# A change to a kernel

A Trainium2 kernel in raw Bass. Each change is traced through the code before it is run; then its result is given, and at the end why.

## The inputs

The reference program's inputs, by name, type and shape:

~~~text
x: float32 [16, 128, 128]
cond_64: float32 [16, 64]
mask_BxS_bf1: bool [16, 128]
L0_cond_wt: float32 [8, 128]
L0_cond_wg: float32 [8, 64]
L0_cond_w_gate: float32 [8, 128, 64]
L0_cond_w_up: float32 [8, 128, 64]
L0_cond_w_down: float32 [8, 64, 128]
L0_cond_sw_gate: float32 [128, 128]
L0_cond_sw_up: float32 [128, 128]
L0_cond_sw_down: float32 [128, 128]
L1_cond_g_norm: float32 [128]
L1_cond_Wq: float32 [128, 1024]
L1_cond_Wkv: float32 [128, 128]
L1_cond_q_scale: float32 [64]
L1_cond_k_scale: float32 [64]
L1_cond_null_attn_bias: float32 [16]
L1_cond_w0: float32 [1, 128]
L1_cond_b0: float32 [128]
L1_cond_g0: float32 [128]
L1_cond_w1: float32 [128, 128]
L1_cond_b1: float32 [128]
L1_cond_g1: float32 [128]
L1_cond_w2: float32 [128, 16]
L1_cond_b2: float32 [16]
L1_cond_Wout: float32 [1024, 128]
L1_cond_g_out: float32 [128]
~~~

## The kernel

This version passes the check below. Parts that the changes do not touch are left out, as marked.

~~~python
from contextlib import ExitStack
import numpy as np
import concourse.bass as bass
from concourse import mybir
F32 = mybir.dt.float32
BF16 = mybir.dt.bfloat16
F16 = mybir.dt.float16
U8 = mybir.dt.uint8
ALU = mybir.AluOpType
ACT = mybir.ActivationFunctionType
AX = mybir.AxisListType
B, T, H = 16, 128, 128
E, M = 8, 64
NH, D = 16, 64
EC = E * M // 128
MC = EC + 1
GB = 4
NG = B // GB
GT = GB * T
HG = 4
HGS = NH // HG
PAIRS = NH // 2
LN_EPS = 1e-5
NEG = -1e30
NORM_MIN = 1e-12
NORM_SCALE = 256.0
SLOPE = 0.01
REL = 2 * T - 1
C_IDENT, C_RANK, C_POS = 0, 128, 128 + B * E
C_FLIP, C_NSEL = C_POS + 1, C_POS + 129
CONST = C_NSEL + PAIRS * NH
C_FIRST, C_LAST = slice(0, C_FLIP), slice(C_FLIP, CONST)
ROWS = 6 * H + 2 * NH + 3 * D
def head_view(ap, g):
    v = ap.rearrange("p (G i r) -> p G r i", G=NH // 8, r=2)
    return v[:, g // 2, g % 2, :]
def build(nc, a, out):
    ctx = ExitStack()
    with ctx:
        def sb(name, shape, dt=F32):
            return ctx.enter_context(nc.sbuf_tensor(name, shape, dt))
        def psum(name, shape, dt=F32):
            return ctx.enter_context(nc.psum_tensor(name, shape, dt))
        def sem(name):
            return ctx.enter_context(nc.semaphore(name))
# ... lines 46 to 120 left out
        qT = sb("qT", [128, PAIRS, T])
# ... lines 122 to 144 left out
        scratch = nc.dram_tensor("relbias_scratch", (NH, REL), F32, kind="Internal").ap()
# ... lines 146 to 159 left out
        m_gs = sem("m_gs")
        t_s, t_pT, t_av, t_q, t_kv, t_qT, t_kT, t_oT, t_anT, t_out = (sem(n) for n in (
            "t_s", "t_pT", "t_av", "t_q", "t_kv", "t_qT", "t_kT", "t_oT", "t_anT", "t_out"))
        c_exp, c_pT, c_q2, c_kv, c_kk, c_kT, c_qT, c_oT, c_anT, c_lnq, c_lno, c_out = (sem(n) for n in (
            "c_exp", "c_pT", "c_q2", "c_kv", "c_kk", "c_kT", "c_qT", "c_oT", "c_anT", "c_lnq", "c_lno", "c_out"))
        e_s, e_mx, e_nm, e_pl, e_dn, e_on, e_sq, e_ss, e_nq, e_qh, e_nl, e_st, e_var, e_no, e_mr = (
            sem(n) for n in ("e_s", "e_mx", "e_nm", "e_pl", "e_dn", "e_on", "e_sq", "e_ss", "e_nq", "e_qh", "e_nl",
                             "e_st", "e_var", "e_no", "e_mr"))
        settled = sem("settled")
        g_xn, g_bias, g_v, g_o = (sem(n) for n in ("g_xn", "g_bias", "g_v", "g_o"))
        block = ctx.enter_context(nc.Block())
        def settle(engine):
            engine.sem_inc(settled, 1)
        def live(m):
            return not isinstance(m, int) or 0 <= m < B
        def later(m):
            return not isinstance(m, int) or m > 0
        @block.sync
        def _(sp):
            def load(dst, src, s):
                sp.dma_start(dst, src).then_inc(s, 16)
# ... lines 181 to 216 left out
            def store(m):
                sp.wait_ge(g_o, 2 * m + 2)
                sp.dma_start(out[bass.ds(m, 1)].rearrange("o t h -> (o t) h"), ores[:]).then_inc(d_out, 16)
            with sp.Fori(0, B) as m:
                store(m)
            sp.wait_ge(d_out, 16 * B)
        L_ROUTE, L_POS, L_MOE, L_ATT = 16 * 3, 16 * 4, 16 * 7, 16 * 10
        GATE, UP = (bk[1], bk[2], bk[1], bk[2], bk[0]), (bk[3], bk[4], bk[3], bk[4], bq[:, 1, :])
        CB, Y = bk[5], bq[:, 0, :]
        @block.tensor
        def _(pe):
# ... lines 228 to 232 left out
            def logits(g):
                pe.wait_ge(one["a_xT"], g + 1)
                for b in range(g * GB, (g + 1) * GB):
                    last = mm(bk[5][:, b * E:(b + 1) * E], xT[:, b * T:(b + 1) * T], wtT[:], start=False,
                              stop=(b == B - 1), skip_group_check=True)
                if g == NG - 1:
                    last.then_inc(one["p_lg"], 1)
            pe.wait_ge(one["v_wt"], 3)
            mm(bk[0][0:B, 64:64 + E], condT[:], wgT[:], start=True, stop=True).then_inc(one["p_gl"], 1)
            for g in range(NG):
# ... lines 243 to 246 left out
                if g == 0:
                    pe.wait_ge(one["v_gld"], 1)
                    pe.wait_ge(one["v_ones"], 1)
                    mm(bk[5][:, 0:B * E], ones[0:B, :], gl[:].rearrange("p b e -> p (b e)"), start=True, stop=False,
                       skip_group_check=True)
                else:
                    logits(g - 1)
            logits(NG - 1)
# ... lines 255 to 259 left out
            def gate_up(q, c):
                x_q = xT[:, bass.ds(q * GT, GT)]
                first = isinstance(q, int) and q == 0
                if c in (2, 3):
                    read = MC * q + c - 1
                elif not first:
                    read = MC * q if c == EC else MC * q - 2 + c
                if c in (2, 3) or not first:
                    pe.wait_ge(m_lk, read)
                mm(GATE[c][:], wg[:, c, :], x_q, start=True, stop=True).then_inc(m_gate, 1)
                if c in (2, 3) or not first:
                    pe.wait_ge(m_hu, read)
                mm(UP[c][:], wu[:, c, :], x_q, start=True, stop=True).then_inc(m_up, 1)
            def coefficients(q, c):
                if c > 0 or not isinstance(q, int) or q > 0:
                    pe.wait_ge(m_h, EC * q + c)
                settle(pe)
                mm(CB[:], esel[:, c, :], cT[:, bass.ds(q * GT, GT)], start=True, stop=True).then_inc(m_cb, 1)
            def down(q, c):
                if c < EC:
                    pe.wait_ge(m_h, EC * q + c + 1)
                else:
                    pe.wait_ge(m_hu, MC * q + MC)
                if c == 0:
                    if not isinstance(q, int) or q > 0:
                        pe.wait_ge(m_x1, q)
                    mm(Y, zrow[:, 0:128], zrow[:], start=True, stop=False, skip_group_check=True)
# ... lines 287 to 311 left out
                    pe.wait_ge(one["a_fro"], 1)
                    mm(bq[:, 1, 0:1], ones[:], fro[:, 1:2], start=True, stop=True).then_inc(one["p_fro"], 1)
                if c == 4:
                    pe.wait_ge(one["v_relT"], 2)
                    pe.wait_ge(one["v_fro"], 1)
                gate_up(0, c)
                if c < EC:
                    coefficients(0, c)
                down(0, c - 2)
            with pe.Fori(1, NG) as q:
                for c in range(MC):
                    gate_up(q, c)
                    if c < EC:
                        coefficients(q, c)
                    if c >= 2:
                        down(q, c - 2)
                    else:
                        down(q - 1, c + 3)
            down(NG - 1, 3)
            down(NG - 1, 4)
            SB, PTB, OB, MB, XB = (bk[0], bk[1]), bk[2], bk[3], bk[4], bk[5]
            def scores(m, g):
                if not live(m):
                    return
                pe.wait_ge(c_qT, 2 * m + 1 + g // 2)
                pe.wait_ge(c_kT, m + 1)
                if later(m) or g >= 2:
                    pe.wait_ge(e_s, 4 * m + g - 1)
                half = slice(D * (g % 2), D * (g % 2) + D)
                for i in range(HG):
                    last = mm(SB[g % 2][:, i * T:(i + 1) * T], qT[half, HG * (g // 2) + i, :], kT[half, :],
                              start=True, stop=True)
                last.then_inc(t_s, 1)
            def probs_T(m, g):
                if not live(m):
                    return
                pe.wait_ge(c_exp, 4 * m + g + 1)
                if later(m) or g >= 1:
                    pe.wait_ge(e_pl, 4 * m + g)
                for i in range(HG):
                    last = tr(PTB[:, i * T:(i + 1) * T], pr[:, g % 2, i, :], ident)
                last.then_inc(t_pT, 1)
            def values(m, g):
                if not live(m):
                    return
                pe.wait_ge(e_pl, 4 * m + g + 1)
                pe.wait_ge(g_v, 2 * m + 2)
                if later(m) or g >= 1:
                    pe.wait_ge(e_on, 4 * m + g)
                for i in range(HG):
                    o = OB[:, i * (D + 1):(i + 1) * (D + 1)]
                    mm(o, pTh[:, g % 2, i, :], vaug[:, 0, :], start=True, stop=False)
                    mm(o, pTh[:, g % 2, i, :], vaug[:, 1, :], start=False, stop=False)
                    last = mm(o, pTl[:, g % 2, i, :], vaug[:, 0, :], start=False, stop=True)
                last.then_inc(t_av, 1)
            def queries(m, half):
                if not live(m):
                    return
                pe.wait_ge(g_xn, m + 1)
                if later(m):
                    pe.wait_ge(c_qT, 2 * m - 1 + half)
                mm(bq[:, half, :], xnb[:], wq[:, half * 512:(half + 1) * 512], start=True, stop=True).then_inc(t_q, 1)
            def keys_values(m):
                if not live(m):
                    return
                pe.wait_ge(g_xn, m + 1)
                if later(m):
                    pe.wait_ge(c_kT, m)
                mm(MB[:, 0:NH + 2 * D], xnb[:], wkvn[:], start=True, stop=True).then_inc(t_kv, 1)
            def queries_T(m, half):
                if not live(m):
                    return
                pe.wait_ge(e_qh, 2 * m + half + 1)
                for c in range(4):
                    cc = 4 * half + c
                    last = tr(bq[:, half, c * T:(c + 1) * T], qh[:, 2 * cc:2 * cc + 2, :].rearrange("p h d -> p (h d)"),
                              ident)
                last.then_inc(t_qT, 1)
            def keys_T(m):
                if not live(m):
                    return
                pe.wait_ge(c_kk, m + 1)
                if not isinstance(m, int) or m > 1:
                    pe.wait_ge(c_anT, m - 1)
                tr(MB[:, 0:T], kk[:].rearrange("p r d -> p (r d)"), ident).then_inc(t_kT, 1)
            def outputs_T(m, half):
                if not live(m):
                    return
                pe.wait_ge(e_on, 4 * m + 2 * half + 2)
                if half == 1:
                    pe.wait_ge(c_oT, 2 * m + 1)
                elif later(m):
                    pe.wait_ge(c_out, m)
                for c in range(4 * half, 4 * half + 4):
                    last = tr(XB[:, (c % 4) * T:(c % 4 + 1) * T], on[:, 2 * c:2 * c + 2, :].rearrange("p h d -> p (h d)"),
                              ident)
                last.then_inc(t_oT, 1)
            def null_weights_T(m):
                if not live(m):
                    return
                pe.wait_ge(e_on, 4 * m + 4)
                if live(m + 2):
                    pe.wait_ge(c_kv, m + 3)
                else:
                    pe.wait_ge(c_kT, B)
                tr(MB[0:NH, 256:256 + T], an[:], ident).then_inc(t_anT, 1)
            def project(m):
                if not live(m):
                    return
                pe.wait_ge(c_oT, 2 * m + 2)
                pe.wait_ge(c_anT, m + 1)
                for c in range(PAIRS):
                    mm(XB[:, 0:H], oT[:, c, :], wo[:, c, :], start=(c == 0), stop=False)
                mm(XB[:, 0:H], anT[:], nvw[:], start=False, stop=True).then_inc(t_out, 1)
            def step(n):
                p, x = n - 1, n + 1
                outputs_T(p, 0)
                queries(x, 0)
                probs_T(n, 0)
                values(p, 3)
                queries(x, 1)
                scores(n, 3)
                keys_values(x)
                outputs_T(p, 1)
                null_weights_T(p)
                probs_T(n, 1)
                values(n, 0)
                project(p)
                queries_T(x, 0)
                keys_T(x)
                probs_T(n, 2)
                values(n, 1)
                scores(x, 0)
                queries_T(x, 1)
                scores(x, 1)
                values(n, 2)
                probs_T(n, 3)
                scores(x, 2)
            def normalised_T(g, bank):
                pe.wait_ge(m_xn, g + 2)
                for i in range(GB):
                    last = tr(bank[:, i * T:(i + 1) * T], xc[:, g * GB + i, :], ident)
                last.then_inc(one["p_xnT"], 1)
            def biases(g):
                if g >= 2:
                    pe.wait_ge(one["a_bias"], g - 1)
                mm((bk[0], bk[5])[g % 2][:], flip, biasr[:, g * HG:(g + 1) * HG, :].rearrange("p i t -> p (i t)"),
                   start=True, stop=True).then_inc(one["p_bias"], 1)
            pe.wait_ge(m_lk, MC * NG)
            pe.wait_ge(m_hu, MC * NG)
            for g in range(NG - 1):
                normalised_T(g, bk[1 + g])
            pe.wait_ge(d_bias, 16 * HGS)
            biases(0)
            pe.wait_ge(m_h, EC * NG)
            biases(1)
            pe.wait_ge(m_x1, NG)
            pe.wait_ge(one["v_wkvn"], 1)
            queries(0, 0)
            queries(0, 1)
            keys_values(0)
            biases(2)
            biases(3)
            pe.wait_ge(one["a_xnT"], 1)
            pe.wait_ge(one["g_nvblk"], 1)
            pe.wait_ge(one["a_wo"], 2)
            for c in range(PAIRS):
                last = mm(SB[1][0:NH, 0:H], nvblk[:, c, :], wo[:, c, :], start=(c == 0), stop=(c == PAIRS - 1))
            last.then_inc(one["p_nvw"], 1)
            keys_T(0)
            queries_T(0, 0)
            queries_T(0, 1)
            pe.wait_ge(one["a_bias"], HGS)
            scores(0, 0)
            pe.wait_ge(one["a_xnT"], NG - 1)
            pe.wait_ge(one["v_nvw"], 1)
            scores(0, 1)
            normalised_T(NG - 1, XB)
            scores(0, 2)
            pe.wait_ge(one["a_xnT"], NG)
            step(0)
            step(1)
            with pe.Fori(2, B - 1) as n:
                step(n)
            step(B - 1)
            step(B)
        @block.scalar
        def _(act):
            fn = nc.scalar.activation
            nc.scalar.preload_act_table_set("natural_log_exp_and_others")
            def rsqrt_seed(dst, tmp, src, s, base):
                fn(tmp, src, ACT.Ln).then_inc(s, 1)
                act.wait_ge(s, base + 1)
                fn(dst, tmp, ACT.Exp, scale=-0.5).then_inc(s, 1)
            def x_T(g):
                act.wait_ge(one["p_xT"], g + 1)
                fn(xT[:, g * GT:(g + 1) * GT], bk[1 + g][:], ACT.Copy).then_inc(one["a_xT"], 1)
            def deviation(k):
                act.wait_ge(one["v_lnp"], k)
                rsqrt_seed(pstat[:, 11:12], pstat[:, 10:11], pstat[:, 8:9], one["a_r1"], 2 * k - 2)
            def silu(k):
                act.wait_ge(one["v_hg"], k)
                fn(ph[:, 2, :], ph[:, 1, :], ACT.Exp, scale=-1.0).then_inc(one["a_e1"], 1)
# ... lines 515 to 524 left out
            def gate(q, c):
                act.wait_ge(m_gate, MC * q + c + 1)
                if not isinstance(q, int):
                    act.wait_ge(m_hu, MC * q - MC + c + 1)
                fn(gs[:, c, :], GATE[c][:], ACT.Copy, scale=SLOPE).then_inc(m_gs, 1)
# ... lines 530 to 536 left out
            gate(0, 3)
            act.wait_ge(one["v_fro"], 1)
            rsqrt_seed(fro[:, 4:5], fro[:, 3:4], fro[:, 2:3], one["a_fro"], 1)
            gate(0, 4)
            act.wait_ge(one["v_nk"], 1)
            rsqrt_seed(nulls[:, 2:3], nulls[:, 1:2], nulls[:, 0:1], one["a_nk"], 0)
            fn(wkvn[:, NH + D:], wkvn[:, NH + D:], ACT.Copy, scale=fro[:, 4:5]).then_inc(one["a_wo"], 1)
            act.wait_ge(one["v_fror"], 1)
            wo_all = wo[:].rearrange("p c n -> p (c n)")
            fn(wo_all, wo_all, ACT.Copy, scale=fro[:, 5:6]).then_inc(one["a_wo"], 1)
            def token_deviation(r):
                act.wait_ge(m_vr, 2 * r + 2)
                rsqrt_seed(rstd[:, 2, :], rstd[:, 1, :], rstd[:, 0, :], m_sd, 2 * r)
            with act.Fori(1, NG) as q:
                for c in range(MC):
                    gate(q, c)
                token_deviation(q - 1)
            PTB, OB, MB, XB = bk[2], bk[3], bk[4], bk[5]
            def exps(m, g):
                if not live(m):
                    return
                act.wait_ge(e_nm, 4 * m + g + 1)
                if later(m) or g >= 2:
                    act.wait_ge(t_pT, 4 * m + g - 1)
                if later(m):
                    act.wait_ge(e_on, 4 * m - 3 + g)
                hs = slice(HG * g, HG * g + HG)
                fn(pn[:, hs], pnd[:, hs], ACT.Exp)
                for i in range(HG):
                    last = fn(pr[:, g % 2, i, :], ssb[:, g % 2, i, :], ACT.Exp, bias=nm[:, HG * g + i:HG * g + i + 1])
                last.then_inc(c_exp, 1)
            def probs_T(m, g):
                if not live(m):
                    return
                act.wait_ge(t_pT, 4 * m + g + 1)
                if later(m) or g >= 2:
                    act.wait_ge(t_av, 4 * m + g - 1)
                fn(pTh[:, g % 2].rearrange("p i t -> p (i t)"), PTB[:], ACT.Copy).then_inc(c_pT, 1)
            def squared_queries(m, half):
                if not live(m):
                    return
                act.wait_ge(t_q, 2 * m + half + 1)
                if later(m):
                    act.wait_ge(e_sq, 3 * m - 2 + half)
                fn(q2[:, 8 * half:8 * half + 8].rearrange("p h d -> p (h d)"), bq[:, half, :],
                   ACT.Square).then_inc(c_q2, 1)
            def keys_values(m):
                if not live(m):
                    return
                act.wait_ge(t_kv, m + 1)
                if later(m):
                    act.wait_ge(g_v, 2 * m)
                    act.wait_ge(e_nl, 2 * m - 1)
                fn(kvs[:], MB[:, 0:NH + 2 * D], ACT.Copy).then_inc(c_kv, 1)
            def outputs_T(m, half):
                if not live(m):
                    return
                act.wait_ge(t_oT, 2 * m + half + 1)
                if later(m):
                    act.wait_ge(t_out, m)
                fn(oT[:, 4 * half:4 * half + 4, :].rearrange("p c t -> p (c t)"), XB[:], ACT.Copy).then_inc(c_oT, 1)
            def null_weights_T(m):
                if not live(m):
                    return
                act.wait_ge(t_anT, m + 1)
                if later(m):
                    act.wait_ge(t_out, m)
                fn(anT[:], MB[0:NH, 256:256 + T], ACT.Copy).then_inc(c_anT, 1)
            def norm_seeds(m):
                if not live(m):
                    return
                act.wait_ge(e_ss, m + 1)
                if later(m):
                    act.wait_ge(e_nq, 3 * m)
                rsqrt_seed(nw[:, 0, :], lns[:], ss[:], c_lnq, 2 * m)
            def unit_keys(m):
                if not live(m):
                    return
                act.wait_ge(e_nq, 3 * m + 3)
                if later(m):
                    act.wait_ge(t_kT, m)
                fn(kk[:], kvs[:, NH:NH + D].rearrange("p (o d) -> p o d", o=1).to_broadcast([128, 2, D]),
                   ACT.Copy, scale=nw[:, 2, NH:NH + 1]).then_inc(c_kk, 1)
            def keys_T(m):
                if not live(m):
                    return
                act.wait_ge(t_kT, m + 1)
                if later(m):
                    act.wait_ge(t_s, 4 * m)
                fn(kT[:], MB[:, 0:T], ACT.Copy, scale=ksc8[:, 0:1]).then_inc(c_kT, 1)
            def queries_T(m, half):
                if not live(m):
                    return
                act.wait_ge(t_qT, 2 * m + half + 1)
                if later(m):
                    act.wait_ge(t_s, 4 * m - 2 + 2 * half)
                fn(qT[:, 4 * half:4 * half + 4, :].rearrange("p c t -> p (c t)"), bq[:, half, :],
                   ACT.Copy).then_inc(c_qT, 1)
            def output_seed(m):
                if not live(m):
                    return
                act.wait_ge(e_var, m + 1)
                rsqrt_seed(onw[:, 2:3], onw[:, 1:2], onw[:, 0:1], c_lno, 2 * m)
            def output(m):
                if not live(m):
                    return
                act.wait_ge(e_mr, m + 1)
                if later(m):
                    act.wait_ge(g_o, 2 * m - 1)
                fn(olin[:], XB[:, 0:H], ACT.Identity, scale=onw[:, 4:5], bias=nmr[:, 0:1]).then_inc(c_out, 1)
            def step(n):
                p, x = n - 1, n + 1
                probs_T(p, 3)
                exps(n, 0)
                outputs_T(p, 0)
                squared_queries(x, 0)
                probs_T(n, 0)
                exps(n, 1)
                squared_queries(x, 1)
                keys_values(x)
                outputs_T(p, 1)
                null_weights_T(p)
                norm_seeds(x)
                probs_T(n, 1)
                exps(n, 2)
                unit_keys(x)
                queries_T(x, 0)
                keys_T(x)
                probs_T(n, 2)
                output_seed(p)
                exps(n, 3)
                output(p)
                queries_T(x, 1)
            def normalised_T(g, bank):
                act.wait_ge(one["p_xnT"], g + 1)
                fn(xT[:, g * GT:(g + 1) * GT], bank[:], ACT.Copy, scale=gnorm[:, 0:1]).then_inc(one["a_xnT"], 1)
            def biases(g):
                act.wait_ge(one["p_bias"], g + 1)
                fn(bias[:, g * HG:(g + 1) * HG, :].rearrange("p i t -> p (i t)"), (bk[0], bk[5])[g % 2][:],
                   ACT.Copy).then_inc(one["a_bias"], 1)
            for g in range(NG - 1):
                normalised_T(g, bk[1 + g])
            biases(0)
            biases(1)
            squared_queries(0, 0)
            squared_queries(0, 1)
            keys_values(0)
            token_deviation(NG - 1)
            biases(2)
            norm_seeds(0)
            biases(3)
            unit_keys(0)
            keys_T(0)
            queries_T(0, 0)
            queries_T(0, 1)
            normalised_T(NG - 1, XB)
            step(0)
            step(1)
            with act.Fori(2, B - 1) as n:
                step(n)
            step(B - 1)
            step(B)
        @block.vector
        def _(dve):
            v = nc.vector
            done = [0]
            def link(*instrs):
                for ins in instrs:
                    ins.then_inc(v_set, 1)
                done[0] += len(instrs)
                dve.wait_ge(v_set, done[0])
            def newton(dst, y, x, t):
                link(v.tensor_tensor(t, y, y, ALU.mult))
                link(v.scalar_tensor_tensor(out=t, in0=t, scalar=-0.5, in1=x, op0=ALU.mult, op1=ALU.mult))
                link(v.scalar_tensor_tensor(out=dst, in0=t, scalar=1.5, in1=y, op0=ALU.add, op1=ALU.mult))
            v.memset(ones[:], 1.0).then_inc(one["v_ones"], 1)
            v.memset(zrow[:], 0.0)
            v.memset(vaug[:, 0, D:D + 1], 1.0)
# ... lines 715 to 743 left out
            def by_batch(ap):
                return ap.rearrange("p (b o) -> p b o", o=1).to_broadcast([128, B, E])
# ... lines 746 to 792 left out
            def later_group(q):
                return not isinstance(q, int) or q > 0
            def leaky(q, c):
                dve.wait_ge(m_gs, MC * q + c + 1)
                v.tensor_tensor(gs[:, c, :], gs[:, c, :], GATE[c][:], ALU.max).then_inc(m_lk, 1)
            def weighted(q, c):
                dve.wait_ge(m_hu, MC * q + c + 1)
                dve.wait_ge(m_cb, EC * q + c + 1)
                if later_group(q):
                    dve.wait_ge(m_d, MC * q - MC + c + 1)
                v.tensor_tensor(hh[:, c, :], hub[:, c % 2, :], CB[:], ALU.mult).then_inc(m_h, 1)
            def gated(q, c):
                dve.wait_ge(m_up, MC * q + c + 1)
                dve.wait_ge(m_lk, MC * q + c + 1)
                if c == EC and later_group(q):
                    dve.wait_ge(m_d, MC * q)
                dst = hub[:, c % 2, :] if c < EC else hh[:, c, :]
                v.tensor_tensor(dst, gs[:, c, :], UP[c][:], ALU.mult).then_inc(m_hu, 1)
            def groups_tokens(r):
                return xa[:, bass.ds(r * GB, GB), :], xc[:, bass.ds(r * GB, GB), :]
            def residual(r):
                x_r, _ = groups_tokens(r)
                dve.wait_ge(m_d, MC * r + MC)
                v.tensor_tensor(x_r, x_r, Y.rearrange("p (b h) -> p b h", b=GB), ALU.add).then_inc(m_x1, 1)
                dve.wait_ge(m_x1, r + 1)
                settle(dve)
                v.tensor_reduce(msum[:], x_r, AX.X, ALU.add).then_inc(m_st, 1)
            def centre(r):
                x_r, xc_r = groups_tokens(r)
                dve.wait_ge(m_st, 3 * r + 1)
                v.tensor_scalar(nmean[:], msum[:], 1.0 / H, None, ALU.mult).then_inc(m_st, 1)
                dve.wait_ge(m_st, 3 * r + 2)
                v.tensor_tensor(xc_r, x_r, nmean[:].rearrange("p (b o) -> p b o", o=1).to_broadcast([128, GB, H]),
                                ALU.subtract).then_inc(m_st, 1)
            def variance(r):
                dve.wait_ge(m_sq, r + 1)
                settle(dve)
                v.tensor_reduce(var[:], sq[:], AX.X, ALU.add).then_inc(m_vr, 1)
                dve.wait_ge(m_vr, 2 * r + 1)
                v.tensor_scalar(rstd[:, 0, :], var[:], 1.0 / H, LN_EPS, ALU.mult, ALU.add).then_inc(m_vr, 1)
            def deviation(r):
                dve.wait_ge(m_sd, 2 * r + 2)
                v.tensor_tensor(rstd[:, 1, :], rstd[:, 2, :], rstd[:, 2, :], ALU.mult).then_inc(m_nt, 1)
                dve.wait_ge(m_nt, 3 * r + 1)
                v.scalar_tensor_tensor(out=rstd[:, 1, :], in0=rstd[:, 1, :], scalar=-0.5, in1=rstd[:, 0, :],
                                       op0=ALU.mult, op1=ALU.mult).then_inc(m_nt, 1)
                dve.wait_ge(m_nt, 3 * r + 2)
                dve.wait_ge(m_xn, r + 1)
                v.scalar_tensor_tensor(out=rstd[:, 3, :], in0=rstd[:, 1, :], scalar=1.5, in1=rstd[:, 2, :],
                                       op0=ALU.add, op1=ALU.mult).then_inc(m_nt, 1)
# ... lines 843 to 869 left out
            SCALE = 8.0 * NORM_SCALE * NORM_SCALE
# ... lines 871 to 893 left out
                        centre(q - 1)
                    if c == 3:
                        variance(q - 1)
                    if c == 4:
                        deviation(q - 1)
            SB, PTB, OB, XB = (bk[0], bk[1]), bk[2], bk[3], bk[5]
            def biased_scores(m, g):
                if not live(m):
                    return
                dve.wait_ge(t_s, 4 * m + g + 1)
                dve.wait_ge(g_bias, 4 * m + g + 1)
                if later(m) or g >= 2:
                    dve.wait_ge(c_exp, 4 * m + g - 1)
                settle(dve)
                for i in range(HG):
                    h = HG * g + i
                    last = v.tensor_tensor_reduce(ssb[:, g % 2, i, :], SB[g % 2][:, i * T:(i + 1) * T],
                                                  biasm[:, h, :], 1.0, -3e38, ALU.add, ALU.max, mx[:, h:h + 1])
                last.then_inc(e_s, 1)
            def maxima(m, g):
                if not live(m):
                    return
                hs = slice(HG * g, HG * g + HG)
                dve.wait_ge(e_s, 4 * m + g + 1)
                dve.wait_ge(e_nl, 2 * m + 2)
                v.scalar_tensor_tensor(out=nm[:, hs], in0=mx[:, hs], scalar=-1.0, in1=nnl[:, 0, hs],
                                       op0=ALU.mult, op1=ALU.min).then_inc(e_mx, 1)
            def null_shifts(m, g):
                if not live(m):
                    return
                hs = slice(HG * g, HG * g + HG)
                dve.wait_ge(e_mx, 4 * m + g + 1)
                v.tensor_tensor(pnd[:, hs], nm[:, hs], nnl[:, 0, hs], ALU.subtract).then_inc(e_nm, 1)
            def low_part(m, g):
                if not live(m):
                    return
                dve.wait_ge(c_pT, 4 * m + g + 1)
                if later(m) or g >= 2:
                    dve.wait_ge(t_av, 4 * m + g - 1)
                v.tensor_tensor(pTl[:, g % 2].rearrange("p i t -> p (i t)"), PTB[:],
                                pTh[:, g % 2].rearrange("p i t -> p (i t)"), ALU.subtract).then_inc(e_pl, 1)
            o_g = OB[:, 0:HG * (D + 1)].rearrange("p (i d) -> p i d", d=D + 1)
            def sums(m, g):
                if not live(m):
                    return
                dve.wait_ge(t_av, 4 * m + g + 1)
                v.tensor_tensor(den[:, 0, :], o_g[:, :, D], pn[:, HG * g:HG * g + HG], ALU.add).then_inc(e_dn, 1)
            def inverse_sums(m, g):
                if not live(m):
                    return
                dve.wait_ge(e_dn, 8 * m + 2 * g + 1)
                v.reciprocal(den[:, 1, :], den[:, 0, :]).then_inc(e_dn, 1)
            def attention(m, g):
                if not live(m):
                    return
                dve.wait_ge(e_dn, 8 * m + 2 * g + 2)
                if later(m):
                    dve.wait_ge(t_oT, 2 * m - 1 + g // 2)
                    dve.wait_ge(t_anT, m)
                v.tensor_tensor(head_view(an[:], g), pn[:, HG * g:HG * g + HG], den[:, 1, :], ALU.mult)
                on_g = on[:].rearrange("p (G i r) d -> p G r i d", G=2, r=2)[:, g // 2, g % 2]
                v.tensor_tensor(on_g, o_g[:, :, 0:D],
                                den[:, 1, :].rearrange("p (i o) -> p i o", o=1).to_broadcast([128, HG, D]),
                                ALU.mult).then_inc(e_on, 1)
            def query_norms(m, half):
                if not live(m):
                    return
                dve.wait_ge(c_q2, 2 * m + half + 1)
                if later(m):
                    dve.wait_ge(c_lnq, 2 * m - 1)
                v.tensor_reduce(ss[:, 8 * half:8 * half + 8], q2[:, 8 * half:8 * half + 8], AX.X,
                                ALU.add).then_inc(e_sq, 1)
            def key_norm(m):
                if not live(m):
                    return
                dve.wait_ge(c_kv, m + 1)
                v.tensor_tensor_reduce(k2[:], kvs[:, NH:NH + D], kvs[:, NH:NH + D], 1.0, 0.0, ALU.mult, ALU.add,
                                       ss[:, NH:NH + 1]).then_inc(e_sq, 1)
            def scaled_norms(m):
                if not live(m):
                    return
                dve.wait_ge(e_sq, 3 * m + 3)
                v.tensor_scalar(ss[:], ss[:], NORM_MIN ** 2, NORM_SCALE ** 2, ALU.max, ALU.mult).then_inc(e_ss, 1)
            def inverse_norms(m, part):
                if not live(m):
                    return
                if part == 0:
                    dve.wait_ge(c_lnq, 2 * m + 2)
                    v.tensor_tensor(nw[:, 1, :], nw[:, 0, :], nw[:, 0, :], ALU.mult).then_inc(e_nq, 1)
                if part == 1:
                    dve.wait_ge(e_nq, 3 * m + 1)
                    v.scalar_tensor_tensor(out=nw[:, 1, :], in0=nw[:, 1, :], scalar=-0.5, in1=ss[:],
                                           op0=ALU.mult, op1=ALU.mult).then_inc(e_nq, 1)
                if part == 2:
                    dve.wait_ge(e_nq, 3 * m + 2)
                    if later(m):
                        dve.wait_ge(c_kk, m)
                    v.scalar_tensor_tensor(out=nw[:, 2, :], in0=nw[:, 1, :], scalar=1.5, in1=nw[:, 0, :],
                                           op0=ALU.add, op1=ALU.mult).then_inc(e_nq, 1)
            def unit_queries(m, half):
                if not live(m):
                    return
                dve.wait_ge(e_nq, 3 * m + 3)
                if later(m):
                    dve.wait_ge(t_qT, 2 * m - 1 + half)
                hs = slice(8 * half, 8 * half + 8)
                v.tensor_tensor(qh[:, hs], bq[:, half, :].rearrange("p (h d) -> p h d", d=D),
                                nw[:, 2, hs].rearrange("p (h o) -> p h o", o=1).to_broadcast([128, 8, D]),
                                ALU.mult).then_inc(e_qh, 1)
            def null_logits(m):
                if not live(m):
                    return
                dve.wait_ge(e_nq, 3 * m + 3)
                dve.wait_ge(c_kv, m + 1)
                v.scalar_tensor_tensor(out=nnl[:, 1, :], in0=kvs[:, 0:NH], scalar=-1.0, in1=nw[:, 2, 0:NH],
                                       op0=ALU.mult, op1=ALU.mult).then_inc(e_nl, 1)
            def biased_null_logits(m):
                if not live(m):
                    return
                dve.wait_ge(e_nl, 2 * m + 1)
                order = "p (G i r) -> p G r i"
                for G in range(2):
                    last = v.tensor_tensor(nnl[:, 0, :].rearrange("p (G r i) -> p G r i", G=2, r=2)[:, G],
                                           nnl[:, 1, :].rearrange(order, G=2, r=2)[:, G],
                                           nullb.rearrange(order, G=2, r=2)[:, G], ALU.subtract)
                last.then_inc(e_nl, 1)
            def output_sums(m):
                if not live(m):
                    return
                dve.wait_ge(t_out, m + 1)
                v.bn_stats(ost[:], XB[:, 0:H]).then_inc(e_st, 1)
            def output_variance(m):
                if not live(m):
                    return
                dve.wait_ge(e_st, 2 * m + 1)
                if later(m):
                    dve.wait_ge(e_mr, m)
                settle(dve)
                v.bn_aggr(omv[:], ost[:]).then_inc(e_st, 1)
            def step(n):
                p, x = n - 1, n + 1
                sums(p, 3)
                query_norms(x, 0)
                inverse_sums(p, 3)
                maxima(n, 2)
                attention(p, 3)
                low_part(n, 0)
                query_norms(x, 1)
                key_norm(x)
                null_shifts(n, 2)
                scaled_norms(x)
                biased_scores(n, 3)
                inverse_norms(x, 0)
                sums(n, 0)
                inverse_norms(x, 1)
                inverse_sums(n, 0)
                inverse_norms(x, 2)
                maxima(n, 3)
                unit_queries(x, 0)
                low_part(n, 1)
                attention(n, 0)
                output_sums(p)
                null_logits(x)
                null_shifts(n, 3)
                output_variance(p)
                unit_queries(x, 1)
                sums(n, 1)
                low_part(n, 2)
                inverse_sums(n, 1)
                biased_null_logits(x)
                attention(n, 1)
                biased_scores(x, 0)
                sums(n, 2)
                maxima(x, 0)
                inverse_sums(n, 2)
                null_shifts(x, 0)
                biased_scores(x, 1)
                low_part(n, 3)
                maxima(x, 1)
                attention(n, 2)
                null_shifts(x, 1)
                biased_scores(x, 2)
# ... lines 1076 to 1112 left out
        def _(pool):
# ... lines 1114 to 1126 left out
            def squares(r):
                pool.wait_ge(m_st, 3 * r + 3)
                xc_r = xc[:, bass.ds(r * GB, GB), :]
                settle(pool)
                g_.tensor_tensor(sq[:], xc_r, xc_r, ALU.mult).then_inc(m_sq, 1)
# ... lines 1132 to 1138 left out
            def tokens(m):
                if not live(m):
                    return
                if later(m):
                    pool.wait_ge(t_kv, m)
                settle(pool)
                g_.tensor_copy(xnb[:], xT[:, bass.ds(m * T, T)]).then_inc(g_xn, 1)
            def masked_bias(m, g):
                if not live(m):
                    return
                if later(m):
                    pool.wait_ge(e_s, 4 * m - 3 + g)
                hs = slice(HG * g, HG * g + HG)
                settle(pool)
                g_.tensor_tensor(biasm[:, hs, :], bias[:, hs, :], maskb[:, bass.ds(m, 1), :].to_broadcast([128, HG, T]),
                                 ALU.add).then_inc(g_bias, 1)
            def batch_values(m):
                if not live(m):
                    return
                pool.wait_ge(c_kv, m + 1)
                if later(m):
                    pool.wait_ge(t_av, 4 * m)
                settle(pool)
                g_.tensor_copy(vaug[:, 0, 0:D], kvs[:, NH + D:NH + 2 * D]).then_inc(g_v, 1)
                pool.wait_ge(g_v, 2 * m + 1)
                g_.tensor_tensor(vaug[:, 1, 0:D], kvs[:, NH + D:NH + 2 * D], vaug[:, 0, 0:D],
                                 ALU.subtract).then_inc(g_v, 1)
            def output(m):
                if not live(m):
# ... lines 1168 to 1183 left out
                settle(pool)
                g_.tensor_scalar(nmr[:], omv[:, 0:1], onw[:, 4:5], -1.0, ALU.mult, ALU.mult).then_inc(e_mr, 1)
                pool.wait_ge(c_out, m + 1)
                g_.tensor_tensor(osc[:], olin[:], gout, ALU.mult).then_inc(g_o, 1)
                pool.wait_ge(g_o, 2 * m + 1)
                if later(m):
                    pool.wait_ge(d_out, 16 * m)
                settle(pool)
                g_.tensor_tensor(ores[:], osc[:], xa[:, bass.ds(m, 1), :].rearrange("p o h -> p (o h)"),
                                 ALU.add).then_inc(g_o, 1)
            def step(n):
                p, x = n - 1, n + 1
                tokens(x)
                masked_bias(n, 3)
                batch_values(n)
                masked_bias(x, 0)
                masked_bias(x, 1)
                masked_bias(x, 2)
                output(p)
# ... lines 1203 to 1217 left out
_INS = ["x", "cond_64", "mask_BxS_bf1", "L0_cond_w_gate", "L0_cond_w_up", "L0_cond_w_down", "L0_cond_sw_gate",
        "L0_cond_sw_up", "L0_cond_sw_down", "L1_cond_g_norm", "L1_cond_Wq", "L1_cond_Wkv", "L1_cond_q_scale",
        "L1_cond_k_scale", "L1_cond_w1", "L1_cond_w2", "L1_cond_Wout"]
def shape_constants():
# ... lines 1222 to 1229 left out
    rank = np.tile(np.arange(E, 0, -1, dtype=np.float32), (128, B))
# ... lines 1231 to 1235 left out
def packed(inputs):
    names = ("L1_cond_w0", "L1_cond_b0", "L1_cond_g0", "L1_cond_b1", "L1_cond_g1", "L1_cond_g_out", "L1_cond_b2",
             "L1_cond_null_attn_bias")
    vectors = [inputs[n].reshape(-1) for n in names]
    vectors += [inputs["cond_64"][0], inputs["L1_cond_q_scale"], inputs["L1_cond_k_scale"]]
    return {
        "p_rows": np.concatenate(vectors).reshape(1, ROWS),
        "p_router": np.concatenate([inputs["L0_cond_wt"], inputs["L0_cond_wg"]], axis=1),
    }
def kernel(**inputs):
# ... lines 1246 to 1252 left out
    for name, v in named:
# ... lines 1254 to 1256 left out
        aps[name] = nc.dram_tensor(f"in_{name}", v.shape, _mybir.dt.from_np(v.dtype), kind="ExternalInput").ap()
    aps["mask"] = aps["mask_BxS_bf1"]
    out = nc.dram_tensor("out_0", (B, T, H), F32, kind="ExternalOutput").ap()
# ... lines 1260 to 1263 left out
~~~

## The check

Each version is built for the chip and then run in the instruction-level simulator with its race detector on. The run must end, and the outputs must be finite and agree with the reference within bounds. A version can fail by a data race, a semaphore race, a deadlock, NaN or inf, wrong values, a read of memory that it has not written, or a refusal by the build. The simulator fills memory that was never written with NaN and refuses most reads of bytes that still belong to an earlier tile.

## Change 1, to the kernel above

~~~diff
--- before.py
+++ after.py
@@ -333,8 +333,10 @@
             def scores(m, g):
                 if not live(m):
                     return
-                pe.wait_ge(c_qT, 2 * m + 1 + g // 2)
-                pe.wait_ge(c_kT, m + 1)
+                if g < 2:
+                    pe.wait_ge(c_kT, m + 1)
+                else:
+                    pe.wait_ge(c_qT, 2 * m + 2)
                 if later(m) or g >= 2:
                     pe.wait_ge(e_s, 4 * m + g - 1)
                 half = slice(D * (g % 2), D * (g % 2) + D)
@@ -355,7 +357,8 @@
                 if not live(m):
                     return
                 pe.wait_ge(e_pl, 4 * m + g + 1)
-                pe.wait_ge(g_v, 2 * m + 2)
+                if g == 0:
+                    pe.wait_ge(g_v, 2 * m + 2)
                 if later(m) or g >= 1:
                     pe.wait_ge(e_on, 4 * m + g)
                 for i in range(HG):
@@ -367,16 +370,12 @@
             def queries(m, half):
                 if not live(m):
                     return
-                pe.wait_ge(g_xn, m + 1)
-                if later(m):
-                    pe.wait_ge(c_qT, 2 * m - 1 + half)
+                if half == 0:
+                    pe.wait_ge(g_xn, m + 1)
                 mm(bq[:, half, :], xnb[:], wq[:, half * 512:(half + 1) * 512], start=True, stop=True).then_inc(t_q, 1)
             def keys_values(m):
                 if not live(m):
                     return
-                pe.wait_ge(g_xn, m + 1)
-                if later(m):
-                    pe.wait_ge(c_kT, m)
                 mm(MB[:, 0:NH + 2 * D], xnb[:], wkvn[:], start=True, stop=True).then_inc(t_kv, 1)
             def queries_T(m, half):
                 if not live(m):
@@ -391,8 +390,6 @@
                 if not live(m):
                     return
                 pe.wait_ge(c_kk, m + 1)
-                if not isinstance(m, int) or m > 1:
-                    pe.wait_ge(c_anT, m - 1)
                 tr(MB[:, 0:T], kk[:].rearrange("p r d -> p (r d)"), ident).then_inc(t_kT, 1)
             def outputs_T(m, half):
                 if not live(m):
@@ -409,7 +406,6 @@
             def null_weights_T(m):
                 if not live(m):
                     return
-                pe.wait_ge(e_on, 4 * m + 4)
                 if live(m + 2):
                     pe.wait_ge(c_kv, m + 3)
                 else:
@@ -558,8 +554,6 @@
                 act.wait_ge(e_nm, 4 * m + g + 1)
                 if later(m) or g >= 2:
                     act.wait_ge(t_pT, 4 * m + g - 1)
-                if later(m):
-                    act.wait_ge(e_on, 4 * m - 3 + g)
                 hs = slice(HG * g, HG * g + HG)
                 fn(pn[:, hs], pnd[:, hs], ACT.Exp)
                 for i in range(HG):
@@ -569,15 +563,11 @@
                 if not live(m):
                     return
                 act.wait_ge(t_pT, 4 * m + g + 1)
-                if later(m) or g >= 2:
-                    act.wait_ge(t_av, 4 * m + g - 1)
                 fn(pTh[:, g % 2].rearrange("p i t -> p (i t)"), PTB[:], ACT.Copy).then_inc(c_pT, 1)
             def squared_queries(m, half):
                 if not live(m):
                     return
                 act.wait_ge(t_q, 2 * m + half + 1)
-                if later(m):
-                    act.wait_ge(e_sq, 3 * m - 2 + half)
                 fn(q2[:, 8 * half:8 * half + 8].rearrange("p h d -> p (h d)"), bq[:, half, :],
                    ACT.Square).then_inc(c_q2, 1)
             def keys_values(m):
@@ -586,50 +576,37 @@
                 act.wait_ge(t_kv, m + 1)
                 if later(m):
                     act.wait_ge(g_v, 2 * m)
-                    act.wait_ge(e_nl, 2 * m - 1)
                 fn(kvs[:], MB[:, 0:NH + 2 * D], ACT.Copy).then_inc(c_kv, 1)
             def outputs_T(m, half):
                 if not live(m):
                     return
                 act.wait_ge(t_oT, 2 * m + half + 1)
-                if later(m):
-                    act.wait_ge(t_out, m)
                 fn(oT[:, 4 * half:4 * half + 4, :].rearrange("p c t -> p (c t)"), XB[:], ACT.Copy).then_inc(c_oT, 1)
             def null_weights_T(m):
                 if not live(m):
                     return
                 act.wait_ge(t_anT, m + 1)
-                if later(m):
-                    act.wait_ge(t_out, m)
                 fn(anT[:], MB[0:NH, 256:256 + T], ACT.Copy).then_inc(c_anT, 1)
             def norm_seeds(m):
                 if not live(m):
                     return
                 act.wait_ge(e_ss, m + 1)
-                if later(m):
-                    act.wait_ge(e_nq, 3 * m)
                 rsqrt_seed(nw[:, 0, :], lns[:], ss[:], c_lnq, 2 * m)
             def unit_keys(m):
                 if not live(m):
                     return
                 act.wait_ge(e_nq, 3 * m + 3)
-                if later(m):
-                    act.wait_ge(t_kT, m)
                 fn(kk[:], kvs[:, NH:NH + D].rearrange("p (o d) -> p o d", o=1).to_broadcast([128, 2, D]),
                    ACT.Copy, scale=nw[:, 2, NH:NH + 1]).then_inc(c_kk, 1)
             def keys_T(m):
                 if not live(m):
                     return
                 act.wait_ge(t_kT, m + 1)
-                if later(m):
-                    act.wait_ge(t_s, 4 * m)
                 fn(kT[:], MB[:, 0:T], ACT.Copy, scale=ksc8[:, 0:1]).then_inc(c_kT, 1)
             def queries_T(m, half):
                 if not live(m):
                     return
                 act.wait_ge(t_qT, 2 * m + half + 1)
-                if later(m):
-                    act.wait_ge(t_s, 4 * m - 2 + 2 * half)
                 fn(qT[:, 4 * half:4 * half + 4, :].rearrange("p c t -> p (c t)"), bq[:, half, :],
                    ACT.Copy).then_inc(c_qT, 1)
             def output_seed(m):
@@ -641,8 +618,6 @@
                 if not live(m):
                     return
                 act.wait_ge(e_mr, m + 1)
-                if later(m):
-                    act.wait_ge(g_o, 2 * m - 1)
                 fn(olin[:], XB[:, 0:H], ACT.Identity, scale=onw[:, 4:5], bias=nmr[:, 0:1]).then_inc(c_out, 1)
             def step(n):
                 p, x = n - 1, n + 1
@@ -915,7 +890,8 @@
                     return
                 hs = slice(HG * g, HG * g + HG)
                 dve.wait_ge(e_s, 4 * m + g + 1)
-                dve.wait_ge(e_nl, 2 * m + 2)
+                if g == 0:
+                    dve.wait_ge(e_nl, 2 * m + 2)
                 v.scalar_tensor_tensor(out=nm[:, hs], in0=mx[:, hs], scalar=-1.0, in1=nnl[:, 0, hs],
                                        op0=ALU.mult, op1=ALU.min).then_inc(e_mx, 1)
             def null_shifts(m, g):
@@ -928,8 +904,6 @@
                 if not live(m):
                     return
                 dve.wait_ge(c_pT, 4 * m + g + 1)
-                if later(m) or g >= 2:
-                    dve.wait_ge(t_av, 4 * m + g - 1)
                 v.tensor_tensor(pTl[:, g % 2].rearrange("p i t -> p (i t)"), PTB[:],
                                 pTh[:, g % 2].rearrange("p i t -> p (i t)"), ALU.subtract).then_inc(e_pl, 1)
             o_g = OB[:, 0:HG * (D + 1)].rearrange("p (i d) -> p i d", d=D + 1)
@@ -947,9 +921,6 @@
                 if not live(m):
                     return
                 dve.wait_ge(e_dn, 8 * m + 2 * g + 2)
-                if later(m):
-                    dve.wait_ge(t_oT, 2 * m - 1 + g // 2)
-                    dve.wait_ge(t_anT, m)
                 v.tensor_tensor(head_view(an[:], g), pn[:, HG * g:HG * g + HG], den[:, 1, :], ALU.mult)
                 on_g = on[:].rearrange("p (G i r) d -> p G r i d", G=2, r=2)[:, g // 2, g % 2]
                 v.tensor_tensor(on_g, o_g[:, :, 0:D],
@@ -959,8 +930,6 @@
                 if not live(m):
                     return
                 dve.wait_ge(c_q2, 2 * m + half + 1)
-                if later(m):
-                    dve.wait_ge(c_lnq, 2 * m - 1)
                 v.tensor_reduce(ss[:, 8 * half:8 * half + 8], q2[:, 8 * half:8 * half + 8], AX.X,
                                 ALU.add).then_inc(e_sq, 1)
             def key_norm(m):
@@ -986,16 +955,13 @@
                                            op0=ALU.mult, op1=ALU.mult).then_inc(e_nq, 1)
                 if part == 2:
                     dve.wait_ge(e_nq, 3 * m + 2)
-                    if later(m):
-                        dve.wait_ge(c_kk, m)
                     v.scalar_tensor_tensor(out=nw[:, 2, :], in0=nw[:, 1, :], scalar=1.5, in1=nw[:, 0, :],
                                            op0=ALU.add, op1=ALU.mult).then_inc(e_nq, 1)
             def unit_queries(m, half):
                 if not live(m):
                     return
-                dve.wait_ge(e_nq, 3 * m + 3)
-                if later(m):
-                    dve.wait_ge(t_qT, 2 * m - 1 + half)
+                if half == 0:
+                    dve.wait_ge(e_nq, 3 * m + 3)
                 hs = slice(8 * half, 8 * half + 8)
                 v.tensor_tensor(qh[:, hs], bq[:, half, :].rearrange("p (h d) -> p h d", d=D),
                                 nw[:, 2, hs].rearrange("p (h o) -> p h o", o=1).to_broadcast([128, 8, D]),
@@ -1003,8 +969,6 @@
             def null_logits(m):
                 if not live(m):
                     return
-                dve.wait_ge(e_nq, 3 * m + 3)
-                dve.wait_ge(c_kv, m + 1)
                 v.scalar_tensor_tensor(out=nnl[:, 1, :], in0=kvs[:, 0:NH], scalar=-1.0, in1=nw[:, 2, 0:NH],
                                        op0=ALU.mult, op1=ALU.mult).then_inc(e_nl, 1)
             def biased_null_logits(m):
@@ -1026,8 +990,6 @@
                 if not live(m):
                     return
                 dve.wait_ge(e_st, 2 * m + 1)
-                if later(m):
-                    dve.wait_ge(e_mr, m)
                 settle(dve)
                 v.bn_aggr(omv[:], ost[:]).then_inc(e_st, 1)
             def step(n):
~~~

### Trace

**Step 1. The diff, hunk by hunk.**
- PE `scores`: for g<2 only `c_kT` is awaited, for g>=2 only `c_qT`; touches `qT`, `kT`, `bk[0]`, `bk[1]`.
- PE `values`: `g_v` only at g=0; `vaug`.
- PE `queries`, `keys_values`: lose `c_qT`, `c_kT`, and repeats of `g_xn`; `bq`, `MB`=bk[4].
- PE `keys_T` loses `c_anT`; `null_weights_T` loses `e_on`.
- ACT `exps` loses `e_on` (`pn`); `probs_T` loses `t_av` (`pTh`).
- ACT `squared_queries` loses `e_sq` (`q2`); `keys_values` loses `e_nl` (`kvs`); `outputs_T`, `null_weights_T` lose `t_out` (`oT`, `anT`).
- ACT `norm_seeds`, `unit_keys`, `keys_T`, `queries_T`, `output` lose `e_nq`, `t_kT`, `t_s`, `t_s`, `g_o`.
- DVE `maxima` keeps `e_nl` only at g=0; `low_part` loses `t_av`; `attention` loses `t_oT`, `t_anT`.
- DVE `query_norms`, `inverse_norms`, `unit_queries`, `null_logits`, `output_variance` lose `c_lnq`, `c_kk`, `t_qT` and a repeated `e_nq`, `e_nq` and `c_kv`, `e_mr`.

No increment is altered, so targets and totals stay. The orders used below are those of "PSUM — Partial Sum Buffer" in the Trainium skill: ScalarE, VectorE and GpSimdE queues are strict FIFO, and matmuls start and complete in program order. FIFO alone does not make same-engine read-after-write safe.

**Step 2. `scores` in a middle trip.** Does `c_kT >= m+1` cover `qT` chunks 0..3? In ACT `step(n)`, `queries_T(x, 0)` stands before `keys_T(x)`. For m=5, in ACT step 4, the copy into `qT[:, 0:4, :]` makes `c_qT` 11, then the `kT` copy makes `c_kT` 6. PE `scores(5, 0)` waits `c_kT >= 6`, a later instruction of that FIFO. Covered. For g=2, `c_qT >= 12` covers the second half, and `scores(5, 0)` already observed `c_kT`. Steady state holds.

**Step 3. `scores` in the first trip.** The prologue on ACT reads differently: `unit_keys(0)`, `keys_T(0)`, `queries_T(0, 0)`, `queries_T(0, 1)`. Here `c_kT` becomes 1 before the first `qT` copy is even issued. PE runs `keys_T(0)`, `queries_T(0, 0)`, `queries_T(0, 1)`, `pe.wait_ge(one["a_bias"], HGS)`, `scores(0, 0)`. The last waits `c_kT >= 1` only; `later(0)` is false and g=0, so there is no `e_s` wait. It reads `qT[0:64, 0..3, :]`.

Does another wait order ACT's `qT` copy first? `a_bias >= 4` is met by `biases(3)`, before `unit_keys(0)` in ACT's order. `c_kk >= 1` is earlier as well. `e_qh >= 1` and `>= 2` come from DVE `unit_queries`, which waits on `e_nq`; that chain leads to `c_lnq` on ACT, again before `keys_T(0)`. PE's own `t_qT` increments are what the ACT copy waits for, not evidence that it finished. So the pair

`fn(qT[:, 4 * half:4 * half + 4, :]..., bq[:, half, :], ACT.Copy).then_inc(c_qT, 1)` and `mm(SB[g % 2]..., qT[half, HG * (g // 2) + i, :], kT[half, :], ...)`

is unordered for m=0, g=0. The old line demanded `c_qT >= 1`. DVE's prologue is among the left-out lines; the printed function bodies it calls contain no wait on `c_qT`.

**Step 4. `scores(0, 1)` and `scores(0, 2)`.** `scores(0, 1)` follows `a_xnT >= 3`, met by the first three `normalised_T` copies, early on ACT, and `v_nvw >= 1`, whose producer is left out. It reads `qT[64:128, 0..3, :]` and again lacks `c_qT`. `scores(0, 2)` waits `c_qT >= 2` and is sound, but comes after both reads.

**Step 5. PE reuse of banks.** `queries(x, 0)` in step n overwrites `bq` half 0 last read by ACT `queries_T(n, 0)`. `scores(n, 2)` earlier on PE waited `c_qT >= 2n+2`, covering both halves, n=0 included. `keys_values(x)` needs `c_kT >= n+1`, observed by `scores(n, 0)`. `keys_T(x)` shares bk[4] with ACT's read of `MB[0:NH, 256:...]`; `project(p)`, just before in `step`, waits `c_anT >= p+1`. `null_weights_T(p)` follows `outputs_T(p, 1)`, which waits `e_on >= 4p+4`.

**Step 6. ACT overwrites.** `pn` group 0 of x: `null_shifts(x, 0)` sits after `attention(n, 1)` on DVE, so `e_nm` covers `attention(n, 0)`; group 1 follows `attention(n, 2)`, and groups 2 and 3 are issued after `attention(p, 3)`. `pTh`: before PE `probs_T(n, g)` come `values(p, 2)`, `values(p, 3)`, `values(n, 0)`, `values(n, 1)` for g=0..3, so `t_pT` implies them. `q2` rests on `e_qh` observed earlier by PE. `kvs`: `exps(n, 0)` waits on `e_nm`, after `maxima(n, 0)` with `e_nl >= 2n+2`. `oT` and `anT` follow `project(p-1)` on PE. `lns` and `nw[:, 0]` are behind `e_ss`, later on DVE than the previous `inverse_norms`. `kk` is behind ACT's own `t_kT >= x` in `keys_T(x-1)`. `kT` and `qT` half 1 are behind PE `scores(n, 3)`, which precedes their transposes; `qT` half 0 needs only `scores(n, 1)`, a step earlier. `olin`: pool raises `e_mr` after `pool.wait_ge(g_o, 2 * m + 1)` of the previous output.

**Step 7. DVE overwrites.** `pTl` follows `c_pT`, hence `t_pT` and those `values`. `attention(n, 0)` comes after `t_av >= 4n+1`, and PE `values(n, 0)` follows both `outputs_T(p, ...)` and `null_weights_T(p)`. `ss` was released by `c_lnq` in the previous `inverse_norms`. `nw[:, 2]` against ACT `unit_keys(n)`: `low_part(n, 0)` waits `c_pT`, an ACT instruction after it. `qh` is covered by `t_s` waits in `biased_scores(n, ...)`. `maxima` g>0 and `null_logits` inherit waits made earlier on DVE in `step`; their prologue order is left out. `omv`: `t_out >= p+1` leads through `c_out >= p` in PE `outputs_T(p, 0)` to `e_mr >= p`.

**Step 8. Weighing.** The steady-state removals close by transitive order. The prologue does not: ACT issues `keys_T(0)` before `queries_T(0, 0)`, so `c_kT >= 1` says nothing of `qT`. The missing order exists on every schedule and a race detector should report it. A read of unwritten `qT` would need the matmul actually to win, which is only possible, since PE also sits behind `e_qh >= 2`. The forecast is a data race on `qT` between ACT `queries_T(0, 0)` and PE `scores(0, 0)`.

Verdict before the run: it fails with a data race (chance of passing: 6 in 100).

### Result

The version failed with a data race.

~~~text
RaceCondition: Single-core race (core 0)
WRITE(qT) without proper synchronization with prior op READ(qT) which is PE instruction #236, but this WRITE is only synchronized with PE instructions through #231.
Prior Instruction I-404 :  PE Matmult wait:S[c_kT]>=1 out=[dt.float32@bk0_set:[[512, 128], [1, 128]]] in=[dt.float32@kT_set:[[128, 64], [1, 128]], dt.float32@qT_set:[[1024, 64], [1, 128]]] start_tensor_calc=True stop_tensor_calc=True tile_size=(64, 128) tile_position=(0, 0) 
Current Instruction I-1164 : ACT Activation wait:S[t_qT]>=1 out=[dt.float32@qT_set:[[1024, 128], [1, 512]]] in=[dt.float32@bq_set:[[1024, 128], [1, 512]], 0, 1, 0] func=ActivationFunctionType.Copy  update:S[c_qT]++1
~~~

## Trying a fix

Step 3 found it: I-1164 is ACT `queries_T(0, 0)` writing `qT`, I-404 (PE #236) is `scores(0, 0)` behind only `c_kT>=1`. The repair must put that copy before `c_kT` rises; swapping ACT's prologue calls does so, adds no wait, and mends `scores(0, 1)` too.

~~~diff
--- before.py
+++ after.py
@@ -662,6 +662,6 @@
             biases(3)
             unit_keys(0)
+            queries_T(0, 0)
             keys_T(0)
-            queries_T(0, 0)
             queries_T(0, 1)
             normalised_T(NG - 1, XB)
~~~

With the swap the prologue has the order of `step`, so `c_kT >= 1` follows the first `qT` copy; `scores(0, 2)` still waits `c_qT >= 2`. Counts stay. No deadlock shows: PE raises `t_qT` without waiting on `c_kT`, and the old `scores(0, 0)` already needed that copy. The main risk is the left-out DVE prologue, where `null_logits(0)` and `maxima` lean on earlier waits. Chance of passing: 86 in 100.

The patched version passed the check.

The pass confirms that the swap cures the race, and no second fault appeared in the simulator; the patched version was not run on a chip. All the dropped waits stay dropped. Moving the copy ahead of `c_kT` was not the only possible repair: by the code, a wait for `c_qT >= 1` before `scores(0, 0)` would order the read too. What it gives up is in the prologue: ACT's first `kT` copy now stands behind the first `qT` copy and its `t_qT` wait. The forecast's worry about DVE's left-out prologue did not come true, though its order remains unseen.

## Why change 1 failed

A wait on one semaphore can stand for another only if the work behind the second is ordered before the increment that the wait counts. The Trainium skill's architecture page gives the ground: engines run in parallel and synchronize only through semaphores. Before the change, `pe.wait_ge(c_qT, 2 * m + 1 + g // 2)` protected the read in the prologue as well. A chip would be exposed too, because the matmul can read `qT` before it is written.

The trace in hindsight. The forecast of a data race was right. Step 3 decided it: it named the pair that the message reports and ruled out `a_bias`, `c_kk` and `e_qh` as substitutes. Step 4's second read, `scores(0, 1)`, lacks the same wait; whether `v_nvw`, whose producer is left out, orders it is not shown, and the swap covers it in either case.

The message lists the READ as prior, so in this run the matmul was recorded before the copy. The removals argued closed in steps 5 to 7 are supported by the patched version's clean check. Step 7 left DVE's prologue open; its order is not printed, and the pass is the evidence for it.

To carry over. When a wait on one semaphore is dropped because a later increment of the same FIFO engine implies it, check that the two producers stand in that order in the prologue and any epilogue as well as in the loop body.
